# A change to a kernel

A Trainium2 kernel in Tile for eight cores. Each change is traced through the code before it is run; then its result is given, and at the end why.

## The inputs

From the reference program:

~~~python
kernel_name = 'mk_hybrid_d1_jaxref_r8_ecb210'
~~~

The reference program's inputs, by name, type and shape, before any split over the cores:

~~~text
L0_attn_a_x: bfloat16 [4, 1024, 128]
L0_attn_a_Wk: bfloat16 [128, 128]
L0_attn_a_Wq: bfloat16 [128, 128]
L0_attn_a_Wv: bfloat16 [128, 128]
L0_attn_a_Wo: bfloat16 [128, 128]
L0_attn_a_bo: bfloat16 [128]
L0_attn_a_kln_w: bfloat16 [8]
L0_attn_a_kln_b: bfloat16 [8]
L0_attn_a_qln_w: bfloat16 [8]
L0_attn_a_qln_b: bfloat16 [8]
L0_attn_b_ternary_factor_u: bfloat16 [1024, 128]
L0_attn_b_ternary_factor_v: bfloat16 [1024, 128]
L0_ffn_ln1_g: bfloat16 [128]
L0_ffn_ln1_b: bfloat16 [128]
L0_ffn_attn_w: bfloat16 [128, 128]
L0_ffn_ln2_g: bfloat16 [128]
L0_ffn_ln2_b: bfloat16 [128]
L0_ffn_gate_w: bfloat16 [8, 128]
L0_ffn_gate_proj: bfloat16 [8, 512, 128]
L0_ffn_up_proj: bfloat16 [8, 512, 128]
L0_ffn_down_proj: bfloat16 [8, 128, 512]
~~~

## The kernel

This version passes the check below. Parts that the changes do not touch are left out, as marked.

~~~python
from functools import partial as F_
from itertools import chain
import ml_dtypes
import numpy as np
import concourse.tile as tile
from concourse import bass, mybir
from concourse.kernels.custom_comms.operand import DstId, remote_transfer
from concourse.libnrt import (
    PhysicalAddress,
    get_dma_mask_from_physical,
    logical_to_physical_core_id,
)
F32 = mybir.dt.float32
BF = mybir.dt.bfloat16
HF = mybir.dt.float16
AF = mybir.ActivationFunctionType
ALU = mybir.AluOpType
AX = mybir.AxisListType
ET = mybir.EngineType
EPS = 1e-5
GROUPS = [list(range(8))]
SAFE = 75.0
def input_shard_spec():
    return {
        "L0_attn_a_x": (("core_a", "core_b"), None, None),
        "L0_attn_b_ternary_factor_u": ("hbm", None),
        "L0_attn_b_ternary_factor_v": ("hbm", None),
    }
# ... lines 29 to 46 left out
def kernel(tc, ins, outs):
    nc = tc.nc
    out = outs[0][:]
    W = {k[3:]: v[:] for k, v in ins.items()}
# ... lines 51 to 54 left out
    V, S, G, PE = nc.vector, nc.scalar, nc.gpsimd, nc.tensor
    from contextlib import ExitStack
    with ExitStack() as st:
        con = st.enter_context(tc.tile_pool(name="con", bufs=1))
        psF = st.enter_context(tc.tile_pool(name="psF", bufs=2, space=bass.MemoryType.PSUM))
        psV = st.enter_context(tc.tile_pool(name="psV", bufs=4, space=bass.MemoryType.PSUM))
        sm = st.enter_context(tc.tile_pool(name="sm", bufs=2))
        pd = st.enter_context(tc.tile_pool(name="pd", bufs=2, space=bass.MemoryType.DRAM))
        pstk = ExitStack()
        pf1 = pstk.enter_context(tc.tile_pool(name="pf", bufs=2))
        rst = ExitStack()
        raw = rst.enter_context(tc.tile_pool(name="raw", bufs=1))
        def vps(shape, dt=F32, nm="v"):
            return psV.tile(shape, dt, name=nm, tag="v")
        def fps(nm="f"):
            return psF.tile([128, 2, 512], F32, name=nm, tag="f")
        S.preload_act_table_set("natural_log_exp_and_others")
        xall = raw.tile([128, 8, 128], BF, name="xall")
        nc.sync.dma_start(out=xall[:, 0:4], in_=x[0, 0:512].rearrange("(n p) e -> p n e", p=128))
        nc.scalar.dma_start(out=xall[:, 4:8], in_=x[0, 512:1024].rearrange("(n p) e -> p n e", p=128))
        epst = con.tile([128, 1], F32, name="epst")
        mhalf = con.tile([128, 16], F32, name="mhalf")
        V.memset(epst[:], EPS)
        V.memset(mhalf[:], -0.5)
        einv = con.tile([128, 2], F32, name="einv")
        V.memset(einv[:], float(np.exp(-1.0)))
        LD = nc.sync.dma_start
        ident = con.tile([128, 128], BF, name="ident")
        LD(out=ident[:], in_=nc.inline_tensor(cst["ident"], name="c_ident")[:])
        identh = con.tile([128, 128], HF, name="identh")
        V.tensor_copy(out=identh[:], in_=ident[:])
        wqk = raw.tile([128, 2, 128], BF, name="wqk")
        LD(out=wqk[:, 1], in_=W["attn_a_Wk"])
        LD(out=wqk[:, 0], in_=W["attn_a_Wq"])
        hblk = raw.tile([128, 128], BF, name="hblk")
        LD(out=hblk[:], in_=nc.inline_tensor(cst["hblk"], name="c_hblk")[:])
        wv = raw.tile([128, 128], BF, name="wv")
        LD(out=wv[:], in_=W["attn_a_Wv"])
        hmask = raw.tile([128, 24], BF, name="hmask")
        LD(out=hmask[:], in_=nc.inline_tensor(cst["hmask"], name="c_hmask")[:])
        prm = raw.tile([128, 4, 8], BF, name="prm")
        for i, nm in enumerate(("qln_w", "qln_b", "kln_w", "kln_b")):
            LD(out=prm[:, i], in_=W["attn_a_" + nm].unsqueeze(0).broadcast_to([128, 8]))
        qkp = raw.tile([128, 4], F32, name="qkp")
        causal2 = raw.tile([128, 2, 64], BF, name="causal2")
        LD(out=causal2[:], in_=nc.inline_tensor(cst["causal"], name="c_causal")[:].rearrange("o p f -> p o f"))
        causal = raw.tile([128, 2, 32], BF, name="causal")
# ... lines 102 to 105 left out
        aw = raw.tile([128, 128], BF, name="aw")
        LD(out=aw[:], in_=W["ffn_attn_w"])
        gw = raw.tile([8, 128], BF, name="gw")
        LD(out=gw[:], in_=W["ffn_gate_w"])
        wgn = raw.tile([128, 32, 128], BF, name="wgn")
        wun = raw.tile([128, 32, 128], BF, name="wun")
        wdn = raw.tile([128, 8, 512], BF, name="wdn")
        lnp = con.tile([128, 4], BF, name="lnp")
        wo = raw.tile([128, 128], BF, name="wo")
        bo = raw.tile([128, 128], BF, name="bo")
        id32t = con.tile([128, 128], F32, name="id32t")
        xq = raw.tile([128, 2, 2, 128], BF, name="xq")
# ... lines 118 to 135 left out
        fun = con.tile([128, 4, 128], BF, name="fun")
        fvn = con.tile([128, 4, 128], BF, name="fvn")
        LD(out=fun[:], in_=fu.rearrange("(n p) e -> p n e", p=128))
        LD(out=fvn[:], in_=fv.rearrange("(n p) e -> p n e", p=128))
        lnp32 = con.tile([128, 4], F32, name="lnp32")
        xo = con.tile([128, 2, 2, 256], HF, name="xo")
        xr = [con.tile([128, 256], HF, name=f"xr{m}") for m in range(2)]
        gr = [con.tile([128, 256], HF, name=f"gr{m}") for m in range(2)]
        gs = [con.tile([128, 256], HF, name=f"gs{m}") for m in range(2)]
        orv = [con.tile([128, 8, 256], BF, name=f"orv{m}") for m in range(2)]
        omine = [con.tile([128, 256], BF, name=f"omine{m}") for m in range(2)]
        wgT = con.tile([128, 32, 128], HF, name="wgT")
        wuT = con.tile([128, 32, 128], HF, name="wuT")
        wdT = con.tile([128, 32, 128], HF, name="wdT")
        awT = con.tile([128, 128], HF, name="awT")
        gwT = con.tile([128, 8], F32, name="gwT")
        fuT = con.tile([128, 4, 128], HF, name="fuT")
        fvT = con.tile([128, 4, 128], HF, name="fvT")
        def prep_small():
            tp = vps([128, 1024], BF)
            PE.transpose(tp[:, 0:128], aw[:], ident[:])
            PE.transpose(tp[:, 128:136], gw[:], ident[0:8, 0:8])
            V.tensor_copy(out=awT[:], in_=tp[:, 0:128])
            V.tensor_copy(out=gwT[:], in_=tp[:, 128:136])
            V.tensor_copy(out=lnp32[:], in_=lnp[:])
            yield
        def prep_weights(lo, hi):
            wdnv = wdn[:].rearrange("h e (c i) -> h (e c) i", c=4)
            for o in range(lo, hi):
                for src, dst in ((wgn, wgT), (wun, wuT), (wdnv, wdT)):
                    tp = vps([128, 8, 128], BF)
                    for i in range(8):
                        PE.transpose(tp[:, i], src[:, 8 * o + i], ident[:])
                        if i == 3:
                            yield
                    V.tensor_copy(out=dst[:, 8 * o : 8 * o + 8], in_=tp[:])
                    yield
        def prep_b():
            tp = vps([128, 8, 128], BF)
            for i in range(4):
                PE.transpose(tp[:, i], fun[:, i], ident[:])
                PE.transpose(tp[:, 4 + i], fvn[:, i], ident[:])
                if i == 1:
                    yield
            V.tensor_copy(out=fuT[:], in_=tp[:, 0:4])
            V.tensor_copy(out=fvT[:], in_=tp[:, 4:8])
            yield
        def bn(xt, nb, nm):
            s6 = sm.tile([128, nb, 6], F32, name="s6" + nm)
            mv = sm.tile([128, nb, 2], F32, name="mv" + nm)
            for i in range(nb):
                V.bn_stats(out=s6[:, i], in_=xt[:, i])
            for i in range(nb):
                V.bn_aggr(out=mv[:, i], in_=s6[:, i])
            return mv
        x1 = con.tile([128, 4, 128], F32, name="x1")
        x2 = con.tile([128, 4, 128], F32, name="x2")
        A = {}
        SC = float(1.0 / np.sqrt(8.0))
        def attn_setup(pa):
            wm = sm.tile([128, 32], F32, name="wm")
# ... lines 197 to 199 left out
            A["wqkc"] = pa.tile([128, 2, 128], HF, name="wqkc")
# ... lines 201 to 205 left out
            pm = sm.tile([128, 4, 8], F32, name="pm")
# ... lines 207 to 210 left out
            A["wqm"] = sm.tile([128, 2, 16], F32, name="wqm")
# ... lines 212 to 215 left out
            A["kT"] = pa.tile([128, 1024], HF, name="kT")
            A["qm"] = pa.tile([128, 16, 2, 256], HF, name="qm")
            A["va"] = pa.tile([128, 8, 16, 9], BF, name="va")
            V.memset(A["va"][:, :, :, 8:9], 1.0)
            A["xb"] = pa.tile([128, 4, 128], F32, name="xb")
        def guard(pa):
            s2 = sm.tile([128, 4, 8], F32, name="g_s2")
            V.tensor_tensor(out=s2[:], in0=prm[:], in1=prm[:], op=ALU.mult)
            t = sm.tile([128, 4], F32, name="g_t")
# ... lines 225 to 231 left out
            A["flag"] = sm.tile([128, 1], mybir.dt.int32, name="flag")
            V.tensor_scalar(out=A["flag"][:], in0=t[:, 3:4], scalar1=0.0, scalar2=None, op0=ALU.is_equal)
            A["xs"] = pa.tile([128, 4, 128], F32, name="xs")
            G.memset(A["xs"][:], 0.0)
        def attn_true_max(pa):
            kT, qm, va = A["kT"], A["qm"], A["va"]
            mk = pa.tile([128, 2, 512], BF, name="mk_n")
# ... lines 239 to 242 left out
            ss = pa.tile([128, 1024], F32, name="ss")
            Ps = pa.tile([128, 1024], BF, name="Ps")
            PT = pa.tile([128, 8, 128], BF, name="PT")
            mx = pa.tile([128, 2], F32, name="mx")
            os_ = pa.tile([128, 128], HF, name="os")
            osT = pa.tile([128, 128], HF, name="osT")
# ... lines 249 to 286 left out
        def attn_pro(pa, m):
            xm = xall[:, 4 * m : 4 * m + 4]
            mv = bn(xm, 4, "0")
            rs = sm.tile([128, 4], F32, name="rs0")
# ... lines 291 to 295 left out
            xn = pa.tile([128, 4, 128], HF, name=f"xn{m}")
# ... lines 297 to 303 left out
            xnT = pa.tile([128, 512], HF, name=f"xnT{m}")
            V.tensor_copy(out=xnT[:], in_=tp[:].rearrange("p n e -> p (n e)"))
            yield
            if m == 0:
                kq = fps("kq")
                kk, kq_ = kq[:, 0], kq[:, 1, 0:256]
            else:
                kk, kq_ = vps([128, 512], F32, "kk")[:], vps([128, 256], F32, "kq_")[:]
            PE.matmul(kk, lhsT=A["wqkc"][:, 1], rhs=xnT[:], start=True, stop=True)
            PE.matmul(
# ... lines 314 to 320 left out
            sq = pa.tile([128, 768], HF, name=f"sq{m}")
            for lo, hi, src in parts:
                S.activation(sq[:, lo:hi], src, AF.Square, scale=0.25)
            yield
            lv = pa.tile([128, 768], F32, name=f"lv{m}")
            for lo, hi, _ in parts:
                vp = vps([128, hi - lo], F32, "vp")
                PE.matmul(vp[:], lhsT=hblk[:], rhs=sq[:, lo:hi], start=True, stop=True)
                S.activation(lv[:, lo:hi], vp[:], AF.Ln, bias=epst[:])
                S.activation(lv[:, lo:hi], lv[:, lo:hi], AF.Exp, scale=-0.5)
            yield
            A["fin", m] = (parts, lv, xnT)
            yield
        def attn_fin(pa, m):
            parts, lv, xnT = A["fin", m]
            z = pa.tile([128, 768], HF, name=f"z{m}")
            for lo, hi, src in parts:
                V.tensor_tensor(out=z[:, lo:hi], in0=src, in1=lv[:, lo:hi], op=ALU.mult)
            V.tensor_scalar(
                out=A["kT"][:, 512 * m : 512 * m + 512], in0=z[:, 0:512], scalar1=qkp[:, 2:3], scalar2=qkp[:, 3:4],
                op0=ALU.mult, op1=ALU.add,
            )
            for j in (10, 11, 12, 13, 14, 15, 0, 1, 2, 3, 4, 5, 6, 7, 8, 9):
                (G if j >= 10 else V).tensor_scalar(
                    out=A["qm"][:, j, m], in0=z[:, 512:768], scalar1=A["wqm"][:, 0, j : j + 1],
                    scalar2=A["wqm"][:, 1, j : j + 1], op0=ALU.mult, op1=ALU.add,
                )
                if j in (0, 3, 6):
                    yield
            yield
            vv = vps([128, 4, 128])
            for i in range(4):
                PE.matmul(vv[:, i], lhsT=xnT[:, 128 * i : 128 * i + 128], rhs=wv[:], start=True, stop=True)
# ... lines 354 to 357 left out
        def resid():
            for m in range(2):
                G.tensor_tensor(
                    out=A["xb"][:, 2 * m : 2 * m + 2], in0=xq[:, m],
                    in1=bo[:].unsqueeze(1).broadcast_to([128, 2, 128]), op=ALU.add,
                )
                G.tensor_tensor(
                    out=A["xb"][:, 2 * m : 2 * m + 2], in0=A["xb"][:, 2 * m : 2 * m + 2],
                    in1=A["xs"][:, 2 * m : 2 * m + 2], op=ALU.add,
                )
            yield
        def p_tile(pp, kd):
            P = pp.tile([128, 32, 128], BF, name="P")
            if kd > 0:
                G.memzero(P[:, :, 0 : 32 * kd])
            return P
        def attn_scores(pp, fill):
# ... lines 375 to 377 left out
            def do_av(m, bs, kb, Pv, hs):
                av = A["av", m, bs]
                A["left", m, bs] -= len(hs)
                for h in hs:
                    for i in range(len(bs)):
                        PE.matmul(
                            av[:, i, h, 0:9], lhsT=Pv[:, h, i], rhs=va[:, kb, h], start=(m, bs) not in started,
                            stop=(kb == 4 * m + 3), skip_group_check=True,
                        )
                        started.add((m, bs))
            slot = 0
            for m, bs in ((0, (0, 1)), (1, (0,)), (1, (1,))):
                nb, b0 = len(bs), bs[0]
                A["av", m, bs] = vps([128, nb, 16, 16], F32, "av")
                A["left", m, bs] = 16 * (4 * m + 4)
                for kb in range(4 * m + 4):
                    kd = kb - 4 * m
                    qlo = 32 * kd if kd > 0 else 0
                    n = 128 - qlo
                    if m == 0:
                        P = A["P0"][kb]
                    else:
                        if kb % 2 == 0:
                            P2 = pp.tile([128, 32, 128], BF, name="P")
                        P = P2[:, 16 * (kb % 2) : 16 * (kb % 2) + 16]
# ... lines 403 to 405 left out
                    for hp in range(16 // nh):
# ... lines 407 to 422 left out
                        slot += 1
                        for _ in range(max(nh * nb // 8, 2 if len(todo) > 4 else 1)):
                            if todo and todo[0][0] <= slot - (3 if kb < 7 else 1):
                                todo.pop(0)[1]()
                        fill(m, b0, kb, hp)
                    if kd >= 0:
# ... lines 429 to 434 left out
                    k = 8 // nb
                    todo += [(slot, F_(do_av, m, bs, kb, Pv, range(k * c, k * c + k))) for c in range(16 // k)]
            return todo
        def attn_tail(m, bs=(0, 1), x=0):
            nb = len(bs)
            n0 = 2 * m + bs[0]
            av = A["av", m, bs]
            rc = sm.tile([128, nb, 16], F32, name="rc")
            V.reciprocal(out=rc[:], in_=av[:, :, :, 8])
            o = sm.tile([128, nb, 128], HF, name="o")
# ... lines 445 to 449 left out
            yield
            tp = vps([128, nb, 128], HF)
            for i in range(nb):
                PE.transpose(tp[:, i], o[:, i], identh[:])
            oT = sm.tile([128, nb, 128], HF, name="oT")
            V.tensor_copy(out=oT[:], in_=tp[:])
            for _ in range(1 + x):
                yield
            po = vps([128, nb, 128])
            for i in range(nb):
                PE.matmul(po[:, i], lhsT=oT[:, i], rhs=wo[:], start=True, stop=True)
            V.tensor_tensor(out=x1[:, n0 : n0 + nb], in0=po[:], in1=A["xb"][:, n0 : n0 + nb], op=ALU.add)
            yield
        def rstd(out_, in_, n, act_rs):
            if act_rs:
                S.activation(out_, in_, AF.Ln)
                S.activation(out_, out_, AF.Exp, scale=-0.5)
            else:
                with tc.high_priority():
                    G.tensor_tensor(out=out_, in0=in_, in1=mhalf[:, 0:n], op=ALU.pow)
        def ffn_pro(pf, xf, R, i0=0, nb=2, act=False, w=3, x=0):
            if not R:
                R["acc"] = pf.tile([128, 2, 128], F32, name="acc")
                R["tT"] = pf.tile([128, 256], HF, name="tT")
                R["cw"] = sm.tile([128, 2, 8], F32, name="cw")
# ... lines 475 to 477 left out
            vv = sm.tile([128, 2, nb], F32, name="vv")
            V.tensor_scalar(out=vv[:, 0], in0=mv[:, :, 1], scalar1=EPS, scalar2=None, op0=ALU.add)
            V.tensor_scalar(
                out=vv[:, 1], in0=mv[:, :, 1], scalar1=1.0 + EPS, scalar2=EPS * EPS, op0=ALU.mult, op1=ALU.add
            )
            rr = sm.tile([128, 2, nb], F32, name="rr")
# ... lines 484 to 486 left out
            l1 = pf.tile([128, nb, 128], HF, name="l1")
# ... lines 488 to 492 left out
            for _ in range(1 + x):
                yield
            tp = vps([128, nb, 128], HF)
            for i in range(nb):
                PE.transpose(tp[:, i], l1[:, i], identh[:])
            nm = sm.tile([128, nb], F32, name="nm")
            V.tensor_tensor(out=nm[:], in0=mv[:, :, 0], in1=rr[:, 0], op=ALU.mult)
            l1T = pf.tile([128, nb, 128], HF, name="l1T")
            V.tensor_scalar(
                out=l1T[:], in0=tp[:], scalar1=lnp32[:, 0:1], scalar2=lnp32[:, 1:2], op0=ALU.mult, op1=ALU.add
            )
            for _ in range(1 + x):
                yield
            hp = vps([128, nb, 128])
            for i in range(nb):
                PE.matmul(hp[:, i], lhsT=l1T[:, i], rhs=awT[:], start=True, stop=True)
            h = pf.tile([128, nb, 128], F32, name="h")
            for i in range(nb):
                V.scalar_tensor_tensor(
                    out=h[:, i], in0=xt[:, i], scalar=rr[:, 0, i : i + 1], in1=hp[:, i], op0=ALU.mult, op1=ALU.add
                )
            mv2 = bn(h, nb, "g")
            r2 = sm.tile([128, nb], F32, name="r2")
            V.tensor_scalar(out=r2[:], in0=mv2[:, :, 1], scalar1=EPS, scalar2=None, op0=ALU.add)
            rstd(r2[:], r2[:], nb, False)
            for _ in range(w):
                yield
            t0 = pf.tile([128, nb, 128], F32, name="t0")
            for i in range(nb):
# ... lines 522 to 524 left out
                )
            G.tensor_tensor(out=acc, in0=h[:], in1=xt, op=ALU.add)
            for i in range(nb):
                G.tensor_scalar(out=acc[:, i], in0=acc[:, i], scalar1=nm[:, i : i + 1], scalar2=None, op0=ALU.subtract)
            for _ in range(1 + x):
                yield
            tq = vps([128, nb, 128])
            for i in range(nb):
                PE.transpose(tq[:, i], t0[:, i], id32t[:])
            tqf = tq[:].rearrange("p n e -> p (n e)")
            tT32 = pf.tile([128, 128 * nb], F32, name="tT32")
            V.tensor_scalar(out=tT, in0=tqf, scalar1=lnp32[:, 2:3], scalar2=lnp32[:, 3:4], op0=ALU.mult, op1=ALU.add)
            S.activation(tT32[:], tqf, AF.Identity, bias=lnp32[:, 3:4], scale=lnp32[:, 2:3])
            R["n"] = R.get("n", 0) + nb
            yield
            yield
            lp = vps([128, nb, 8])
            for i in range(nb):
                PE.matmul(lp[:, i], lhsT=tT32[:, 128 * i : 128 * i + 128], rhs=gwT[:], start=True, stop=True)
            lg = sm.tile([128, nb, 8], F32, name="lg")
            V.tensor_copy(out=lg[:], in_=lp[:])
            top = sm.tile([128, nb, 8], F32, name="top")
            for i in range(nb):
                V.max(out=top[:, i], in_=lg[:, i])
            mk = sm.tile([128, nb, 8], F32, name="mk")
            V.tensor_tensor(out=mk[:], in0=lg[:], in1=top[:, :, 1:2].broadcast_to([128, nb, 8]), op=ALU.is_ge)
            if act:
                s12 = sm.tile([128, nb, 1], F32, name="s12")
                V.tensor_tensor(out=s12[:], in0=top[:, :, 0:1], in1=top[:, :, 1:2], op=ALU.add)
                V.scalar_tensor_tensor(
                    out=cw, in0=lg[:], scalar=2.0, in1=s12[:].broadcast_to([128, nb, 8]),
# ... lines 556 to 558 left out
                yield
                V.tensor_scalar(out=cw, in0=cw, scalar1=0.5, scalar2=0.5, op0=ALU.mult, op1=ALU.add)
                V.tensor_tensor(out=cw, in0=cw, in1=mk[:], op=ALU.mult)
            else:
                d = sm.tile([128, nb, 1], F32, name="d")
                V.tensor_tensor(out=d[:], in0=top[:, :, 0:1], in1=top[:, :, 1:2], op=ALU.subtract)
                p = sm.tile([128, nb, 1], F32, name="p")
# ... lines 566 to 568 left out
                c = sm.tile([128, 3, nb], F32, name="c")
                pv = p[:].rearrange("p n o -> p (n o)")
                V.tensor_scalar(out=c[:, 0], in0=pv, scalar1=1.0, scalar2=None, op0=ALU.add)
                V.reciprocal(out=c[:, 0], in_=c[:, 0])
                V.tensor_tensor(out=c[:, 1], in0=c[:, 0], in1=pv, op=ALU.mult)
                V.tensor_tensor(out=c[:, 2], in0=c[:, 0], in1=c[:, 1], op=ALU.subtract)
                for i in range(nb):
                    V.tensor_scalar(
                        out=cw[:, i], in0=lg[:, i], scalar1=top[:, i, 0:1], scalar2=c[:, 2, i : i + 1],
                        op0=ALU.is_ge, op1=ALU.mult,
                    )
                for i in range(nb):
                    V.scalar_tensor_tensor(
                        out=cw[:, i], in0=cw[:, i], scalar=c[:, 1, i : i + 1], in1=mk[:, i], op0=ALU.add, op1=ALU.mult
                    )
            yield
        def ffn_both(pf, R, xouts, need, done):
            items = [(m, e) for m in range(2) for e in range(8)]
            st_g, st_a = {}, {}
            def gate(m, e):
                if e == 0:
                    need(m)
                gp = fps("g")
                gv = gp[:].rearrange("p a f -> p (a f)").rearrange("p (c n) -> p c n", n=256)
                for c in range(4):
                    PE.matmul(gv[:, c], lhsT=wgT[:, 4 * e + c], rhs=R[m]["tT"][:], start=True, stop=True)
                sg = st_g[m, e] = pf.tile([128, 4, 256], HF, name="sg", bufs=3)
                S.activation(sg[:], gv, AF.Silu)
            def up_(m, e):
                act = st_a[m, e] = pf.tile([128, 4, 256], HF, name="act", bufs=3)
                for c0 in (0, 2):
                    up = vps([128, 2, 256])
                    for c in range(2):
                        PE.matmul(up[:, c], lhsT=wuT[:, 4 * e + c0 + c], rhs=R[m]["tT"][:], start=True, stop=True)
                    V.tensor_tensor(out=act[:, c0 : c0 + 2], in0=up[:], in1=st_g[m, e][:, c0 : c0 + 2], op=ALU.mult)
            def down(m, e):
                act, cw, acc = st_a[m, e], R[m]["cw"], R[m]["acc"]
                op = vps([128, 2, 128], F32, "op")
                for i in range(2):
                    for c in range(4):
                        PE.matmul(
                            op[:, i], lhsT=act[:, c, 128 * i : 128 * i + 128], rhs=wdT[:, 4 * e + c],
                            start=(c == 0), stop=(c == 3), skip_group_check=True,
                        )
                if e >= 6:
                    for i in range(2):
                        V.scalar_tensor_tensor(
                            out=xouts[m][:, i] if e == 7 else acc[:, i], in0=op[:, i], scalar=cw[:, i, e : e + 1],
                            in1=acc[:, i], op0=ALU.mult, op1=ALU.add,
                        )
                    if e == 7:
                        done(m)
                else:
                    oe = pf.tile([128, 2, 128], F32, name="oe", bufs=3)
                    for i in range(2):
                        S.mul(oe[:, i], op[:, i], cw[:, i, e : e + 1])
                    G.tensor_tensor(out=acc[:], in0=acc[:], in1=oe[:], op=ALU.add)
            gate(*items[0])
            yield
            for k, it in enumerate(items):
                if k + 1 < len(items):
                    gate(*items[k + 1])
                yield
                up_(*it)
                yield
                if k:
                    down(*items[k - 1])
                yield
            down(*items[-1])
            yield
        def mix(main, *others):
            for _ in main:
                for o in others:
                    next(o, None)
            for o in others:
                for _ in o:
                    pass
        def spread(g, n):
            for _ in g:
                for _ in range(n):
                    yield
        def wait_(n, g):
            for _ in range(n):
                yield
            yield from g
        def mix2(main, *others):
            for _ in main:
                for o in others:
                    next(o, None)
        def run(g):
            for _ in g:
                pass
        def b_pro(cc, xt, m):
            xm = xt[:, 2 * m : 2 * m + 2]
            mv = bn(xm, 2, "b")
            rb = sm.tile([128, 2], F32, name="rb")
            V.tensor_scalar(out=rb[:], in0=mv[:, :, 1], scalar1=EPS, scalar2=None, op0=ALU.add)
            with tc.high_priority():
                G.tensor_tensor(out=rb[:], in0=rb[:], in1=mhalf[:, 0:2], op=ALU.pow)
            yield
            xn = sm.tile([128, 2, 128], HF, name="xnb")
            for i in range(2):
                V.tensor_scalar(
                    out=xn[:, i], in0=xm[:, i], scalar1=mv[:, i, 0:1], scalar2=rb[:, i : i + 1],
                    op0=ALU.subtract, op1=ALU.mult,
                )
            yield
            tp = vps([128, 2, 128], HF)
            for i in range(2):
                PE.transpose(tp[:, i], xn[:, i], identh[:])
            V.tensor_copy(out=xo[:, m, 0], in_=tp[:].rearrange("p n e -> p (n e)"))
            send(cc, m, xr[m], xo[:, m, 0])
            yield
        Gsb = con.tile([128, 8, 128], F32, name="Gsb")
        def attn_b(pb, pb2, pq, cc, xt):
            xf = xo[:].rearrange("p m a f -> p (m a f)")
            live = {}
            def prep_a(cp, nm, lo, hi):
                if lo == 0:
                    live[nm, cp] = pb2.tile([128, 1024], HF, name=nm)
                wt = fuT if nm == "uT" else fvT
                ps = vps([128, hi - lo])
                PE.matmul(ps[:], lhsT=wt[:, cp], rhs=xf[:, lo:hi], start=True, stop=True)
                dst = live[nm, cp][:, lo:hi]
                if nm == "vT":
                    S.copy(dst, ps[:])
                else:
                    V.tensor_copy(out=dst, in_=ps[:])
            def prep_v(cp):
                vT = live["vT", cp]
                v1 = pb.tile([128, 8, 128], HF, name="v1")
                tp = vps([128, 8, 128], HF)
                vst = vT[:].rearrange("p (J i t) -> p J t i", J=4, t=2)
                for J in range(4):
                    for t in range(2):
                        PE.transpose(tp[:, 2 * J + t], vst[:, J, t], identh[:])
                V.tensor_copy(out=v1[:], in_=tp[:])
                vr = pb2.tile([128, 4, 8, 128], HF, name="vr")
                live["vr", cp] = vr
                vd = pd.tile([128, 1024], HF, name="vd")
                nc.sync.dma_start(out=vd[:], in_=v1[:].rearrange("p a f -> p (a f)"))
                for g in range(4):
                    nc.sync.dma_start(
                        out=vr[32 * g : 32 * g + 32].rearrange("p J a f -> p J (a f)"),
                        in_=vd[:].rearrange("(J p) f -> p J f", J=4),
                    )
            def prep_u(cp):
                uT = live["uT", cp]
                ut = pb2.tile([128, 8, 128], HF, name="ut")
                live["ut", cp] = ut
                tp = vps([128, 8, 128], HF)
                for i in range(8):
                    PE.transpose(tp[:, i], uT[:, 128 * i : 128 * i + 128], identh[:])
                V.tensor_copy(out=ut[:], in_=tp[:])
            def f_mm(cp, sb, th):
                if ("qt", cp) not in live:
                    live["qt", cp] = pb2.tile([128, 2, 8, 2, 512], HF, name="qt")
                qh = live["qh", cp, sb, th] = pq.tile([128, 2, 512], HF, name="qh")
                uT, vT = live["uT", cp], live["vT", cp]
                fp = fps("F")
                for ci in range(2):
                    PE.matmul(
                        fp[:, ci], lhsT=uT[64 * ci : 64 * ci + 64, 128 * sb : 128 * sb + 128],
                        rhs=vT[64 * ci : 64 * ci + 64, 512 * th : 512 * th + 512], start=True, stop=True,
                        skip_group_check=True,
                    )
                S.activation(qh[:], fp[:], AF.Sigmoid, scale=2.0**-10)
            def f_tr(cp, sb, th):
                V.transpose(
                    out=live["qt", cp][:, th, sb].rearrange("p c f -> p (c f)").bitcast(F32),
                    in_=live["qh", cp, sb, th][:].rearrange("p c f -> p (c f)").bitcast(F32),
                )
            def v2_step(cp, th, s0, s1):
                if s0 == 0:
                    live["v2", cp] = vps([128, 512], F32, "v2")
                v2, ut = live["v2", cp], live["ut", cp]
                for sb in range(s0, s1):
                    for ci in range(2):
                        PE.matmul(
                            v2[64 * ci : 64 * ci + 64, :], lhsT=ut[:, sb, 64 * ci : 64 * ci + 64],
                            rhs=live["qh", cp, sb, th][:, ci], start=(sb == 0), stop=(sb == 7), skip_group_check=True,
                        )
                if s1 < 8:
                    return
                if ("v2s", cp) not in live:
                    live["v2s", cp] = pb2.tile([128, 2, 512], HF, name="v2s")
                V.tensor_scalar(
                    out=live["v2s", cp][:, th], in0=v2[:], scalar1=2.0**-10, scalar2=None, op0=ALU.mult
                )
            def v1_step(cp, q):
                if q == 0:
                    live["v1p", cp] = [vps([128, 256], F32, f"v1p{g}") for g in range(4)]
                v1p, vr = live["v1p", cp], live["vr", cp]
                qtv = live["qt", cp][:].rearrange("p h s c (J k t) -> p c h J t s k", J=8, t=2)
                for Jr in range(2 * q, 2 * q + 2):
                    J = Jr
                    JB, Jq = J // 4, J % 4
                    for t in range(2):
                        for ci in range(2):
                            for g in range(4):
                                PE.matmul(
                                    v1p[g][64 * ci : 64 * ci + 64].rearrange("p (s k) -> p s k", k=32),
                                    lhsT=vr[32 * g : 32 * g + 32, Jq, 2 * JB + t, 64 * ci : 64 * ci + 64],
                                    rhs=qtv[32 * g : 32 * g + 32, ci, J // 8, J % 8, t],
                                    start=(Jr == 0 and t == 0), stop=(Jr == 15 and t == 1), skip_group_check=True,
                                )
                if q == 7:
                    v1s = pb.tile([128, 8, 4, 32], HF, name="v1s")
                    live["v1s", cp] = v1s
                    for g in range(4):
                        dst = v1s[:, :, g]
                        src = v1p[g][:].rearrange("p (s k) -> p s k", k=32)
                        V.tensor_scalar(out=dst, in0=src, scalar1=2.0**-10, scalar2=None, op0=ALU.mult)
            OWN, PEER = (0, 1, 4, 5), (2, 3, 6, 7)
            def proj(cp, blocks, dst, add=None):
                v1s, v2s = live["v1s", cp], live["v2s", cp]
                nb_ = len(blocks)
                gp = vps([128, nb_, 128])
                for i, tb in enumerate(blocks):
                    o = 128 * (tb % 4)
                    PE.matmul(
                        gp[:, i], lhsT=v2s[:, tb // 4, o : o + 128], rhs=fvn[:, cp],
                        start=(i == 0), stop=False, skip_group_check=True,
                    )
                for i, tb in enumerate(blocks):
                    PE.matmul(
                        gp[:, i], lhsT=v1s[:, tb].rearrange("p g k -> p (g k)"), rhs=fun[:, cp],
                        start=False, stop=True, skip_group_check=True,
                    )
                if add is None:
                    V.tensor_copy(out=dst, in_=gp[:])
                else:
                    V.tensor_tensor(out=dst, in0=gp[:], in1=add, op=ALU.add)
            def proj_all(cp, own):
                d = Gsb[:, 0:4] if own else Gsb[:, 4:8]
                proj(cp, OWN if own else PEER, d, (xt[:] if own else None) if cp == 0 else d)
            def proj_last(m):
                sl = slice(4 + 2 * m, 6 + 2 * m)
                proj(3, PEER[2 * m : 2 * m + 2], gs[m][:].rearrange("p (n e) -> p n e", n=2), Gsb[:, sl])
                send(cc, 2 + m, gr[m], gs[m][:])
                d = Gsb[:, 2 * m : 2 * m + 2]
                proj(3, OWN[2 * m : 2 * m + 2], d, d)
            pend = []
            def steps(*ss):
                for t_ in ss:
                    f_mm(*t_)
                    pend.append(F_(f_tr, *t_))
            with tc.manual_schedule(engines={ET.PE, ET.DVE}):
                bp = b_pro(cc, xt, 1)
                V.tensor_copy(out=xo[:, 0, 1], in_=xr[0][:])
                prep_a(0, "vT", 0, 512)
                prep_a(0, "uT", 0, 512)
                next(bp)
                steps((0, 0, 0), (0, 1, 0))
                next(bp)
                steps((0, 2, 0))
                run(bp)
                pend.pop(0)()
                steps((0, 3, 0))
                pend.pop(0)()
                prep_a(0, "uT", 512, 768)
                steps((0, 4, 0), (0, 5, 0))
                while len(pend) > 1:
                    pend.pop(0)()
                prep_a(0, "vT", 512, 768)
                V.tensor_copy(out=xo[:, 1, 1], in_=xr[1][:])
                prep_a(0, "uT", 768, 1024)
                prep_a(0, "vT", 768, 1024)
                steps((0, 6, 0), (0, 7, 0))
                prep_u(0)
                while len(pend) > 1:
                    pend.pop(0)()
                prep_v(0)
                for cp in range(4):
                    pv, nx = cp - 1, cp + 1
                    P = [[] for _ in range(8)]
                    if cp:
                        v1 = [F_(v1_step, pv, q) for q in range(8)]
                        P[0] += v1[0:3]
                        P[1] += v1[3:6]
                        P[2] += v1[6:8]
                        P[3] += [F_(v2_step, pv, 1, 0, 4)]
                        P[4] += [F_(v2_step, pv, 1, 4, 8)]
                        P[5 if cp == 3 else 6] += [F_(proj_all, pv, False), F_(proj_all, pv, True)]
                    if cp < 3:
                        P[3 if cp else 4] += [F_(prep_a, nx, "vT", 0, 512)]
                        P[4] += [F_(prep_a, nx, "vT", 512, 1024)]
                        P[5] += [F_(prep_a, nx, "uT", 0, 512), F_(prep_a, nx, "uT", 512, 1024), F_(prep_v, nx)]
                        P[6] += [F_(prep_u, nx)]
                        P[7] += [F_(v2_step, cp, 0, 0, 8)]
                    else:
                        P[6] += [F_(v2_step, 3, 0, 0, 8)]
                        P[7] += [F_(v1_step, 3, q) for q in range(4)]
                    for bu in range(0 if cp else 4, 8):
                        steps((cp, (2 * bu) % 8, bu // 4), (cp, (2 * bu) % 8 + 1, bu // 4))
                        for f in P[bu]:
                            f()
                            if len(pend) > 1:
                                pend.pop(0)()
                        while len(pend) > 1:
                            pend.pop(0)()
                for f in pend:
                    f()
                for q in range(4, 8):
                    v1_step(3, q)
                proj_last(0)
                v2_step(3, 1, 0, 8)
                proj_last(1)
        def send(cc, slot, dst, src):
            for arm in tc.SwitchCoreId([ET.Pool], n=512):
                node = arm.node_id_4
# ... lines 880 to 895 left out
        def finish(cc, m, xm):
            V.tensor_copy(out=omine[m][:], in_=xm.rearrange("p n e -> p (n e)"))
            cc.remote_dma_broadcast_einops(orv[m][:], omine[m][:], remote_sem=cc.sems[4 + m], repeat="R p f -> S p R f")
        def store(cc, m):
            cc.wait_inc(cc.sems[4 + m], 16, acquire=[orv[m][:]])
            nc.sync.dma_start(
                out=ov[m], in_=orv[m][:].rearrange("q (t p) f -> q t (p f)", p=2)
            )
        shared = [t[:] for t in xr + gr + orv]
        with tc.collective(replica_groups=GROUPS, shared_outs=shared, sems=6) as cc:
            pf = pf1
            R = [{}, {}]
            pa = rst.enter_context(tc.tile_pool(name="pa", bufs=1))
            pp = rst.enter_context(tc.tile_pool(name="pp", bufs=4))
# ... lines 910 to 915 left out
            with tc.If(unsafe > 0):
                run(attn_fin(pa, 0))
                run(attn_fin(pa, 1))
                attn_true_max(pa)
            with tc.manual_schedule(engines={ET.PE, ET.DVE, ET.Pool}):
                pw = chain(prep_weights(0, 4), prep_b())
                next(pw)
                run(attn_fin(pa, 0))
                next(pw)
                fin1 = attn_fin(pa, 1)
                fp0 = chain(resid(), attn_tail(0), ffn_pro(pf, x1[:, 0:2], R[0]))
                fp1 = chain(attn_tail(1, (0,)), ffn_pro(pf, x1[:, 2:4], R[1], 0, 1))
                def fill(m, b, kb, hp):
                    if m == 0 and kb > 0:
                        next(fin1, None)
                    if m == 1:
                        if b == 0 and kb == 0 and hp == 0:
                            run(fin1)
                            run(prep_small())
                        if kb < 4 and b == 0 or hp == 0 and kb < 6:
                            next(pw, None)
                        if A["left", 0, (0, 1)] == 0:
                            next(fp0, None)
                        if A["left", 1, (0,)] == 0:
                            next(fp1, None)
                todo = attn_scores(pp, fill)
                run(fp0)
                ch = chain(attn_tail(1, (1,), 1), ffn_pro(pf, x1[:, 2:4], R[1], 1, 1, True, 4, 1))
                bq = []
                def need(m):
                    while m and R[1].get("n", 0) < 2:
                        next(fp1, None)
                        next(ch, None)
                def done(m):
                    if m == 0:
                        bq.append(spread(b_pro(cc, x2, 0), 3))
                mo = ffn_both(pf, R, [x2[:, 0:2], x2[:, 2:4]], need, done)
                for k, _ in enumerate(mo):
                    if k == 0:
                        for _, f in todo:
                            f()
                    next(fp1, None)
                    next(ch, None)
                    if k >= 2 and k % 3 != 1:
                        next(pw, None)
                    if bq:
                        next(bq[0], None)
                run(bq[0])
            rst.close()
            pstk.close()
            with tc.tile_pool(name="pb", bufs=1) as pb, tc.tile_pool(name="pb2", bufs=2) as pb2, tc.tile_pool(name="pq", bufs=16) as pq:
                attn_b(pb, pb2, pq, cc, x2)
            with tc.tile_pool(name="pf2", bufs=2) as pf:
                R = [{}, {}]
                x3, x4 = x1, x2
                dm = pf.tile([128, 1], F32, name="dm")
                S.activation(dm[:], epst[:], AF.Silu)
                def x3_(m):
                    V.tensor_tensor(
                        out=x3[:, 2 * m : 2 * m + 2], in0=gr[m][:].rearrange("p (n e) -> p n e", n=2),
                        in1=Gsb[:, 2 * m : 2 * m + 2], op=ALU.add,
                    )
                    yield
                with tc.manual_schedule(engines={ET.PE, ET.DVE, ET.Pool}):
                    chs = [
                        chain(x3_(m), ffn_pro(pf, x3[:, 2 * m : 2 * m + 2], R[m], 0, 2, True, 3 + m, m))
                        for m in range(2)
                    ]
                    def need(m):
                        k = 0
                        while R[m].get("n", 0) < 2:
                            next(chs[m])
                            if m == 0 and k in (7, 8):
                                next(chs[1])
                            k += 1
                    def done(m):
                        finish(cc, m, x4[:, 2 * m : 2 * m + 2])
                    for _ in ffn_both(pf, R, [x4[:, 0:2], x4[:, 2:4]], need, done):
                        next(chs[0], None)
                        next(chs[1], None)
# ... lines 996 to 998 left out
~~~

## The check

Each version is built for the chip and then run in the instruction-level simulator with its race detector on. The run must end, and the outputs must be finite and agree with the reference within bounds. A version can fail by a data race, a semaphore race, a deadlock, NaN or inf, wrong values, a read of memory that it has not written, or a refusal by the build. The simulator fills memory that was never written with NaN and refuses most reads of bytes that still belong to an earlier tile. Tile gives a tile its slot at its first write; tiles of one tag take their slots in the order in which the code first writes them, while other ready work may be reordered; a deadlock over slots is found when the kernel is built.

## Change 1, to the kernel above

~~~diff
--- before.py
+++ after.py
@@ -582,7 +582,7 @@
                         out=cw[:, i], in0=cw[:, i], scalar=c[:, 1, i : i + 1], in1=mk[:, i], op0=ALU.add, op1=ALU.mult
                     )
             yield
-        def ffn_both(pf, R, xouts, need, done):
+        def ffn_both(pf, R, xouts, need, done, last=lambda sg: None):
             items = [(m, e) for m in range(2) for e in range(8)]
             st_g, st_a = {}, {}
             def gate(m, e):
@@ -594,6 +594,8 @@
                     PE.matmul(gv[:, c], lhsT=wgT[:, 4 * e + c], rhs=R[m]["tT"][:], start=True, stop=True)
                 sg = st_g[m, e] = pf.tile([128, 4, 256], HF, name="sg", bufs=3)
                 S.activation(sg[:], gv, AF.Silu)
+                if (m, e) == (1, 7):
+                    last(sg)
             def up_(m, e):
                 act = st_a[m, e] = pf.tile([128, 4, 256], HF, name="act", bufs=3)
                 for c0 in (0, 2):
@@ -712,14 +714,14 @@
                         out=vr[32 * g : 32 * g + 32].rearrange("p J a f -> p J (a f)"),
                         in_=vd[:].rearrange("(J p) f -> p J f", J=4),
                     )
-            def prep_u(cp):
+            def prep_u(cp, lo=0, hi=8):
                 uT = live["uT", cp]
-                ut = pb2.tile([128, 8, 128], HF, name="ut")
-                live["ut", cp] = ut
-                tp = vps([128, 8, 128], HF)
-                for i in range(8):
-                    PE.transpose(tp[:, i], uT[:, 128 * i : 128 * i + 128], identh[:])
-                V.tensor_copy(out=ut[:], in_=tp[:])
+                if lo == 0:
+                    live["ut", cp] = pb2.tile([128, 8, 128], HF, name="ut")
+                tp = vps([128, hi - lo, 128], HF)
+                for i in range(lo, hi):
+                    PE.transpose(tp[:, i - lo], uT[:, 128 * i : 128 * i + 128], identh[:])
+                V.tensor_copy(out=live["ut", cp][:, lo:hi], in_=tp[:])
             def f_mm(cp, sb, th):
                 if ("qt", cp) not in live:
                     live["qt", cp] = pb2.tile([128, 2, 8, 2, 512], HF, name="qt")
@@ -809,58 +811,84 @@
                 d = Gsb[:, 2 * m : 2 * m + 2]
                 proj(3, OWN[2 * m : 2 * m + 2], d, d)
             pend = []
+            fdone = set()
             def steps(*ss):
                 for t_ in ss:
+                    if t_ in fdone:
+                        continue
+                    fdone.add(t_)
                     f_mm(*t_)
                     pend.append(F_(f_tr, *t_))
             with tc.manual_schedule(engines={ET.PE, ET.DVE}):
                 bp = b_pro(cc, xt, 1)
-                V.tensor_copy(out=xo[:, 0, 1], in_=xr[0][:])
+                def pops(n):
+                    while len(pend) > n:
+                        pend.pop(0)()
                 prep_a(0, "vT", 0, 512)
                 prep_a(0, "uT", 0, 512)
                 next(bp)
-                steps((0, 0, 0), (0, 1, 0))
+                steps((0, 0, 0))
+                prep_a(1, "vT", 0, 512)
                 next(bp)
+                steps((0, 1, 0))
+                prep_a(1, "uT", 0, 512)
+                pops(1)
+                run(bp)
                 steps((0, 2, 0))
-                run(bp)
-                pend.pop(0)()
+                pops(1)
+                prep_a(0, "uT", 512, 768)
                 steps((0, 3, 0))
-                pend.pop(0)()
-                prep_a(0, "uT", 512, 768)
-                steps((0, 4, 0), (0, 5, 0))
-                while len(pend) > 1:
-                    pend.pop(0)()
-                prep_a(0, "vT", 512, 768)
+                prep_u(0, 0, 4)
+                pops(1)
+                steps((0, 4, 0))
+                pops(1)
+                steps((0, 5, 0))
+                v2_step(0, 0, 0, 4)
                 V.tensor_copy(out=xo[:, 1, 1], in_=xr[1][:])
+                pops(1)
                 prep_a(0, "uT", 768, 1024)
-                prep_a(0, "vT", 768, 1024)
-                steps((0, 6, 0), (0, 7, 0))
-                prep_u(0)
-                while len(pend) > 1:
-                    pend.pop(0)()
+                prep_a(0, "vT", 512, 1024)
+                steps((1, 0, 0))
+                pops(1)
+                steps((0, 6, 0))
+                prep_u(0, 4, 8)
                 prep_v(0)
+                pops(1)
+                steps((0, 7, 0))
+                pops(1)
+                steps((1, 1, 0))
+                v2_step(0, 0, 4, 8)
+                pops(1)
+                steps((1, 2, 0))
+                pops(1)
+                steps((1, 3, 0))
+                pops(1)
                 for cp in range(4):
                     pv, nx = cp - 1, cp + 1
                     P = [[] for _ in range(8)]
                     if cp:
                         v1 = [F_(v1_step, pv, q) for q in range(8)]
-                        P[0] += v1[0:3]
-                        P[1] += v1[3:6]
-                        P[2] += v1[6:8]
+                        P[0] += v1[4:6] if cp == 1 else v1[0:3]
+                        P[1] += v1[6:8] if cp == 1 else v1[3:6]
+                        P[2] += [] if cp == 1 else v1[6:8]
                         P[3] += [F_(v2_step, pv, 1, 0, 4)]
                         P[4] += [F_(v2_step, pv, 1, 4, 8)]
                         P[5 if cp == 3 else 6] += [F_(proj_all, pv, False), F_(proj_all, pv, True)]
                     if cp < 3:
-                        P[3 if cp else 4] += [F_(prep_a, nx, "vT", 0, 512)]
+                        if cp:
+                            P[3] += [F_(prep_a, nx, "vT", 0, 512)]
                         P[4] += [F_(prep_a, nx, "vT", 512, 1024)]
-                        P[5] += [F_(prep_a, nx, "uT", 0, 512), F_(prep_a, nx, "uT", 512, 1024), F_(prep_v, nx)]
+                        P[5] += [F_(prep_a, nx, "uT", 0, 512)] if cp else []
+                        P[5] += [F_(prep_a, nx, "uT", 512, 1024), F_(prep_v, nx)]
                         P[6] += [F_(prep_u, nx)]
-                        P[7] += [F_(v2_step, cp, 0, 0, 8)]
+                        P[7] += [F_(v2_step, cp, 0, 0, 8)] if cp else [F_(v1_step, 0, q) for q in range(4)]
                     else:
                         P[6] += [F_(v2_step, 3, 0, 0, 8)]
                         P[7] += [F_(v1_step, 3, q) for q in range(4)]
                     for bu in range(0 if cp else 4, 8):
                         steps((cp, (2 * bu) % 8, bu // 4), (cp, (2 * bu) % 8 + 1, bu // 4))
+                        if cp == 1 and bu == 0:
+                            pops(0)
                         for f in P[bu]:
                             f()
                             if len(pend) > 1:
@@ -949,8 +977,13 @@
                 def done(m):
                     if m == 0:
                         bq.append(spread(b_pro(cc, x2, 0), 3))
-                mo = ffn_both(pf, R, [x2[:, 0:2], x2[:, 2:4]], need, done)
+                def last(sg):
+                    dm = pf.tile([128, 1], F32, name="dm")
+                    S.activation(dm[:], sg[:, 0, 0:1], AF.Sigmoid)
+                mo = ffn_both(pf, R, [x2[:, 0:2], x2[:, 2:4]], need, done, last)
                 for k, _ in enumerate(mo):
+                    if k == 42:
+                        V.tensor_copy(out=xo[:, 0, 1], in_=xr[0][:])
                     if k == 0:
                         for _, f in todo:
                             f()
~~~

### Trace

1. The diff in order.
 - `ffn_both` gains `last`. `gate(1,7)` calls it with the `sg` tile.
 - `prep_u` takes `lo, hi`. Tag "ut" is allocated at `lo == 0`, and a "v" PSUM tile of `hi-lo` blocks is used.
 - `fdone` makes `steps` skip tuples already issued.
 - The prologue of `attn_b` is reordered: `prep_a(1, ..., 0, 512)`, split `prep_u(0)`, split `v2_step(0,0)`, early (1,0..3,0). Tags vT, uT, ut, qh, qt, v and f are involved.
 - The P lists for cp 0 and 1 change: `v1_step(0, 0..3)` moves into P[7] of cp 0, the v2 entry there goes, and `pops(0)` is added at cp 1, bu 0.
 - In the FFN loop a `dm` tile in the first pf pool is written by a Sigmoid, and the `xo[:, 0, 1]` copy from `xr[0]` moves to `k == 42`.

2. `last`: `S.activation(dm[:], sg[:, 0, 0:1], AF.Sigmoid)` reads one column per partition of an SBUF fp16 tile that the Silu just above wrote, and writes a [128,1] F32 tile. ScalarE may do both. `pf` is the kernel's local, set by `pf = pf1`, and at the call it still names that open pool; the later rebinding to pf2 comes after. The new tag costs a few tens of bytes times 2. The SBUF total cannot be formed because allocations are hidden. The second `ffn_both` call uses the default lambda.

3. Is `xr[0]` received before the copy at k 42? The generator yields k=0 after the first gate, then item i yields at 1+3i, 2+3i and 3+3i. `down(items[k-1])` precedes the third, so down(0,7) runs in item 8 before k=27, and `done(0)` fills `bq`. `spread(...,3)` is advanced at k=27 (first part of `b_pro`), k=30 (xn) and k=33 (transpose, write of `xo[:,0,0]`, `send`). The send is thus issued nine trips before the copy. The receive wait sits in `send`, whose lines are left out; the copy follows it in code order, as the old copy in `attn_b` did.

4. Could that earlier copy hang two cores against each other? DVE runs in code order here and holds at k=42 until the peer's data lands. The peer's send at its own k=33 needs `xo[:, 0, 0]`, made before its own k=42 copy. No send in slot 0 depends on any core's later DVE work, so no cycle forms. `xo` lives in `con`, so it outlives `rst.close()`.

5. Written before read in the prologue. `xf` columns 0:256 are m0 own, 256:512 m0 peer, 512:768 m1 own and 768:1024 m1 peer.
 - `prep_a` on 0:512 for cp 0 and 1 needs the two m0 parts, both written in the FFN loop.
 - `prep_a(0,"uT",512,768)` follows `run(bp)`, which writes `xo[:,1,0]`.
 - `prep_a(0,"uT",768,1024)` and `prep_a(0,"vT",512,1024)` follow the copy from `xr[1]`, itself after the slot 1 send.
 - (0,4,0) and (0,5,0) read uT 512:768, already made; (0,6,0) and (0,7,0) come after 768:1024.
 - (1,0..3,0) read uT1 0:512 and vT1 0:512, both made.

6. Split `prep_u` and `v2_step`. `prep_u(0,0,4)` reads uT 0:512 and fills ut 0:4; `v2_step(0,0,0,4)` reads ut 0..3 and qh (0,0..3,0), all issued. `prep_u(0,4,8)` reads 512:1024 after both pieces. `v2_step(0,0,4,8)` follows (0,7,0). Accumulation starts at sb 0 and stops at sb 7. The v2 tile owns a 2 KiB bank, so other matmuls' start flags do not clear its bits; the Trainium skill's PSUM page limits that clearing to the bank and quadrants written.

7. Do the four "v" slots suffice while v2 is open? Between its halves come four allocations: two `prep_a`, `prep_u`, `prep_v`. Three slots are free. `prep_v` needs one back, and the first `prep_a` returns its slot by a DVE copy that lies earlier in DVE order than anything waiting on `prep_v`. That holds if slots come from whichever is free. A strict ring would put prep_v on v2's slot and stick; but the passing `attn_scores` keeps one `av` tile open while `prep_weights` and the `fp0` chain together take more than four "v" tiles, so slots are not a strict ring. The second half of v2 is then reached.

8. `v1_step(0,0..3)` in P[7] takes all four "v" slots until q 7. Earlier holders are drained by copies ordered before, on DVE or on ScalarE for vT. What asks for a "v" slot between? The rest of cp 0 bu 7 has only transposes; cp 1 bu 0 runs `v1[4:6]`, bu 1 runs `v1[6:8]`, and `f_mm` uses tag "f". Nothing does. The next request is `v2_step(0,1,0,4)` at cp 1 bu 3, after release.

9. Transposes before v1. q 0..3 cover J 0..7, th 0, every sb; all eight (0,sb,0) transposes have been popped before bu 7, since the pending list keeps only the newest. q 4..7 cover th 1. After cp 0 bu 7 one transpose, (0,7,1), remains pending. At cp 1 bu 0 both tuples are in `fdone`, so nothing is appended, and `pops(0)` issues it before `v1[4]`. Without that line an unwritten part of qt would have been read; the line closes it. vr comes from `prep_v(0)`, issued in the prologue.

10. qh, 16 slots. Order: (0,0..5,0), (1,0,0), (0,6,0), (0,7,0), (1,1,0), then v2 frees eight (0,*,0), then (1,2,0), (1,3,0). At cp 0 bu 7 live tiles are 4+8 = 12. cp 1 bu 2 and 3 add (1,4..7,0): 16 exactly. `v2_step(0,1,0,4)` in bu 3 frees four before bu 4 adds two: 14. bu 4 then frees four more. At bu 7 of cp 1 there are 8+8 = 16, then `v2_step(1,0,0,8)` frees eight. The limit is met and not exceeded.

11. Other tags. qt, uT, vT, ut, vr and v2s have two slots: cp 0 and cp 1 occupy them, and cp 2's first writes in cp 1 P[3] onward follow the last cp 0 reads of vT and uT. vr0 is released by `v1[7]` in bu 1, before `prep_v(2)` in P[5]. v1s(0) is read by `proj_all` in P[6] of cp 1, before v1s(1) in cp 2. The dropped cp 0 list entries are each issued once in the prologue: vT1 and uT1 0:512, and v2 th 0. Upper halves remain in P[4] and P[5], before (1,4,0) and `prep_v(1)`.

12. Weighing. No fault is found. The riskiest new access is the v1 read of qt th 1 at cp 1 bu 0, closed by `pops(0)`; next is the `xr[0]` copy, closed by the send at k=33. What remains open is the hidden receive in `send` and the SBUF total. The forecast is a pass.

Verdict before the run: it passes the check (chance of passing: 88 in 100).

### Result

The version passed the check.

## Why change 1 passed

A near version read memory that it had not written, or went out of bounds:

~~~text
concourse.bass_interp.WorkerFailure: Worker process crashed during simulation: 1 (exit code 1), 2 (exit code 1), 3 (exit code 1), 4 (exit code 1), 7 (exit code 1), 8 (exit code 1)
Worker 1 raised RuntimeError: Attempt to read data for sbuf tensor qt_2824 (id: 227) accessed memory that's potentially conflicting with
- wun_159 (line 111, id: 23)
(The other workers' errors are in this exception's `raised`, and on stderr.)
~~~

From that version to this one:

~~~diff
--- before.py
+++ after.py
@@ -888,4 +888,6 @@
                     for bu in range(0 if cp else 4, 8):
                         steps((cp, (2 * bu) % 8, bu // 4), (cp, (2 * bu) % 8 + 1, bu // 4))
+                        if cp == 1 and bu == 0:
+                            pops(0)
                         for f in P[bu]:
                             f()
~~~

The change could most easily have broken where `v1_step(0, 4)` runs. Step q reads `J` 2q and 2q+1, so q = 4 is the first to read `qt` with th = 1, over all eight `sb`.

After cp 0 bu 7 one transpose is still pending, `f_tr(0, 7, 1)`, because that trip drains only `while len(pend) > 1`. At cp 1 bu 0, `steps` finds (1, 0, 0) and (1, 1, 0) in `fdone` and appends nothing. `P[0]` is `v1[4:6]`, and the loop calls `f()` before it tests `len(pend) > 1`. The added `pops(0)` issues that transpose first.

The near version differs only in those two lines, and its read of `qt_2824` hit bytes still belonging to `wun_159`, a tile of the closed `raw` pool. The message names no instruction; in the printed code only `v1_step` reads `qt`, and without the two lines the one part read before its transpose is sb = 7, th = 1 of cp 0's `qt`, first by `v1_step(0, 4)`.

Before the change, cp 1 bu 0 appended two transposes and ran `v1[0:3]`, which reads th = 0 only. The pending one was popped there, before `v1[4]` in bu 1.

The rule, from the check's text and the message: most reads of bytes that still belong to an earlier tile are refused until the new tile writes them.

On a chip. No chip run of this version is shown, and a pass in the simulator leaves that open.

The trace in hindsight. The forecast was right. Step 9 decided it: it found the pending (0,7,1), the empty append at cp 1 bu 0, and `pops(0)`.

Step 10 has one false count, "then v2 frees eight (0,*,0)": after (1,1,0) only `v2_step(0, 0, 4, 8)` runs, which frees four. The other four were freed by `v2_step(0, 0, 0, 4)`, before (1,0,0). The later totals of 12, 14 and 16 stand.

Step 3's receive wait lies in left-out lines of `send`. Step 7's argument on slot order rests partly on left-out lines of `attn_scores`. The pass settles for the check that slots, SBUF space and the early `xr[0]` copy hold.

To carry over. When a change makes a step skip work already issued, check whether a queue that was drained only by new entries still empties before its last entry's output is read.
